# A change to a kernel

A Trainium2 kernel in Tile for eight cores. Each change is traced through the code before it is run; then its result is given, and at the end why.

## The kernel

This version passes the check below.

~~~python
from contextlib import ExitStack
import numpy as np
import ml_dtypes
from concourse import mybir
import concourse.bass as bass
BF = mybir.dt.bfloat16
F16 = mybir.dt.float16
F32 = mybir.dt.float32
U32 = mybir.dt.uint32
ALU = mybir.AluOpType
ACT = mybir.ActivationFunctionType
ALL = ("core_a", "core_b", "hbm")
CAP = 320
NT = 384
def input_shard_spec():
    return {
        "x": (None, ALL, None),
        "ctx_2048": (None, ALL, None),
        "L0_xattn_ssm_kernel": (ALL, None),
        "L0_xattn_D": (ALL,),
        "L0_ffn_w1": (ALL, None, None),
        "L0_ffn_b1": (ALL, None),
        "L0_ffn_w2": (ALL, None, None),
        "L0_ffn_b2": (ALL, None),
    }
def _consts():
    p = np.arange(128)
    return -(p[:, None] >= p[None, :]).astype(np.float32).astype(ml_dtypes.bfloat16)
def _consts16():
    iota = np.broadcast_to(np.arange(1, NT + 1, dtype=np.float32), (128, NT))
    eye = np.eye(128, dtype=np.float32)
    return np.concatenate([eye, iota], axis=1).astype(np.float16)
def _consts32():
    p = np.arange(128, dtype=np.float32)
    last = p % (CAP - 256) + 257
    cols = [p + 1, p + 129, last] + [np.full(128, i, np.float32) for i in range(8)]
    return np.stack(cols, axis=1).astype(np.float32)
def kernel(tc, ins, outs):
    with tc.manual_schedule():
        _body(tc, ins, outs)
def _body(tc, ins, outs):
    nc = tc.nc
    x, ctx = ins["x"], ins["ctx_2048"]
    kern, Dp = ins["L0_xattn_ssm_kernel"], ins["L0_xattn_D"]
    gw, w1, b1, w2, b2 = (ins["L0_ffn_" + k] for k in ("gating_w", "w1", "b1", "w2", "b2"))
    g1, g2 = ins["g_xattn"], ins["g_ffn"]
    out = outs[0]
    G = [list(range(8))]
    V, S, P, PE, SP = nc.vector, nc.scalar, nc.gpsimd, nc.tensor, nc.sync
    cbf = nc.inline_tensor(_consts(), name="cbf")
    c16 = nc.inline_tensor(_consts16(), name="c16")
    c32 = nc.inline_tensor(_consts32(), name="c32")
    with ExitStack() as es:
        sb = es.enter_context(tc.sbuf_pool(name="sb", bufs=1))
        ps = es.enter_context(tc.psum_pool(name="ps", bufs=1))
        def st(shape, dt, name):
            return sb.tile(shape, dt, name=name)
        def pw(shape, dt, name):
            return ps.tile(shape, dt, name=name, tag="w", bufs=4)
        def pz(shape, dt, name, tag):
            return pw(shape, dt, name) if tag == "w" else ps.tile(shape, dt, name=name, tag=tag)
        xs, cs = st([128, 256], BF, "xs"), st([128, 256], BF, "cs")
        ds = st([128, 2], BF, "ds")
        DI = st([128, 2, 128], BF, "DI")
        gs = st([128, 2], BF, "gs")
        K = st([128, 128], BF, "K")
        K16 = st([128, 128 + NT], F16, "K16")
        K32 = st([128, 11], F32, "K32")
        Wg = st([128, 2, 8], F16, "Wg")
        Tw = st([128, 512], BF, "Tw")
        Tw2 = st([128, 512], BF, "Tw2")
        kq = st([1, 2, 256], BF, "kq")
        tgI = st([128, 128], F16, "tgI")
        Wgt = st([128, 2, 8], F16, "Wgt")
        kp = st([1, 2, 256], BF, "kp")
        gt = st([128, 2, 8], BF, "gt")
        W1 = st([128, 2, 1024], BF, "W1")
        W1c = st([128, 2, 1024], BF, "W1c")
        cmb = st([128, 1024], BF, "cmb")
        TD = st([128, 128], BF, "TD")
        W2 = st([128, 8, 256], BF, "W2")
        b1r = st([8, 128], BF, "b1r")
        b2b = st([128, 256], BF, "b2b")
        ones = st([128, 128], BF, "ones")
        I = st([128, 128], BF, "I")
        eps = st([128, 1], F32, "eps")
        mean1 = st([128, 128], BF, "mean1")
        hT = st([128, 8, CAP], BF, "hT")
        dum = ps.tile([128, 512], F32, name="dum", tag="dum")
        wm = st([128, 512], BF, "wm")
        def warm(n, cols=512):
            for _ in range(n):
                PE.matmul(dum[:, 0:cols], wm[:, 0:128], wm[:, 0:cols], start=True, stop=True)
        P.memset(kp[:, :, 0:128], 0.0)
        V.memset(wm[:], 0.0)
        V.memset(ones[:], 1.0)
        S.preload_act_table_set("natural_log_exp_and_others")
        P.dma_start(out=kp[0:1, :, 128:256], in_=kern[:, 0:128].rearrange("(o h) l -> o h l", o=1))
        SP.dma_start(out=xs[:], in_=x[:, :, :].rearrange("b c l -> (b c) l"))
        SP.dma_start(out=cs[:], in_=ctx[:, :, :].rearrange("b c l -> (b c) l"))
        SP.dma_start(out=ds[:], in_=Dp[:].rearrange("(o h) -> o h", o=1).broadcast_to([128, 2]))
        SP.dma_start(out=gt[:], in_=gw[:, :].rearrange("(k p) e -> p k e", p=128))
        kps = kp[0:1, :, :]
        src = bass.AP(tensor=kps.tensor, offset=kps.offset + 128, ap=[list(kps.ap[0]), [-1, 128], [1, 384]])
        SP.dma_start(out=Tw[:, 0:384], in_=src)
        P.dma_start(out=gs[:, 0:1], in_=g1[:].rearrange("(o h) -> o h", o=1).broadcast_to([128, 1]))
        P.affine_select(I[:], ones[:], pattern=[[-1, 128]], compare_op=ALU.is_equal, fill=0.0, base=0, channel_multiplier=1)
        P.dma_start(out=kq[:], in_=kern[:, :].rearrange("(o h) l -> o h l", o=1))
        P.dma_start(out=gs[:, 1:2], in_=g2[:].rearrange("(o h) -> o h", o=1).broadcast_to([128, 1]))
        kqs = kq[0:1, :, :]
        src = bass.AP(tensor=kqs.tensor, offset=kqs.offset + 128, ap=[list(kqs.ap[0]), [-1, 128], [1, 384]])
        SP.dma_start(out=Tw2[:, 0:384], in_=src)
        TA, TB = (t[:].rearrange("p (h w) -> p h w", h=2)[:, :, 0:128] for t in (Tw, Tw2))
        SP.dma_start(out=W1[:], in_=w1[0, :, :].rearrange("(k p) h -> p k h", p=128))
        SP.dma_start(out=K32[:], in_=c32[:, :])
        SP.dma_start(out=K[:], in_=cbf[:, :])
        SP.dma_start(out=K16[:], in_=c16[:, :])
        V.memset(eps[:], 1e-5)
        V.memset(mean1[:], -1.0 / 256.0)
        gf = st([128, 2], F32, "gf")
        tg = st([128, 2], F32, "tg")
        oT = st([128, 2, 128], BF, "oT")
        def gate(k):
            g = slice(k, k + 1)
            V.tensor_scalar(gf[:, g], gf[:, g], 1.0, -0.5, ALU.add, ALU.mult)
            V.reciprocal(gf[:, g], gf[:, g])
            V.tensor_scalar(tg[:, g], gf[:, g], 1.0, None, ALU.add)
        bst = st([128, 6], F32, "bst")
        mv = st([128, 2], F32, "mv")
        rs = st([128, 1], F32, "rs")
        q = st([128, 256], BF, "q")
        cT = st([128, 2, 128], BF, "cT")
        xT = st([128, 2, 128], BF, "xT")
        qT = st([128, 2, 128], BF, "qT")
        def transposes(src_t):
            pt = pw([128, 2, 128], BF, "pt")
            for k in range(2):
                PE.transpose(pt[:, k, :], src_t[:, k * 128 : (k + 1) * 128], I[:])
            return pt
        warm(4)
        V.bn_stats(bst[:], xs[:])
        V.tensor_scalar(gf[:, 0:1], gs[:, 0:1], 30.0, 2.0, ALU.min, ALU.mult)
        S.activation(gf[:, 0:1], gf[:, 0:1], ACT.Exp)
        V.bn_aggr(mv[:], bst[:])
        gate(0)
        P.tensor_tensor(
            DI[:], I[:].unsqueeze(1).broadcast_to([128, 2, 128]), ds[:].unsqueeze(2).broadcast_to([128, 2, 128]), ALU.mult
        )
        mr = st([128, 8, 2], BF, "mr")
        xr = st([128, 8, 256], BF, "xr")
        nrr = st([128, 8, 1], F32, "nrr")
        wr = st([128, 8, 1], F32, "wr")
        PIECES = [(6, 2), (4, 2), (3, 1), (2, 1), (1, 1), (0, 1)]
        NP = len(PIECES)
        sd = [st([128, 8, 32 * n], BF, f"sd{k}") for k, (_, n) in enumerate(PIECES)]
        rv = [st([128, 8, 32 * n], BF, f"rv{k}") for k, (_, n) in enumerate(PIECES)]
        fw = [st([128, 2, 256], BF, f"fw{k}") for k in range(4)]
        fa = [fw[b0 // 2][:, b0 % 2 : b0 % 2 + n, :] for b0, n in PIECES]
        fo = [st([128, 32 * n], BF, f"fo{k}") for k, (_, n) in enumerate(PIECES)]
        xo = [st([128, 32 * n], BF, f"xo{k}") for k, (_, n) in enumerate(PIECES)]
        outs_all = [mr[:], xr[:], nrr[:], wr[:]] + [t[:] for t in rv + fw]
        cc = es.enter_context(tc.collective(replica_groups=G, shared_outs=outs_all, sems=10 + NP))
        def unmix(dst, pt):
            S.copy(dst[:].rearrange("p m (c b) -> p m c b", b=8), pt[:].rearrange("p m (b c) -> p m c b", b=8))
        unmix(cT, transposes(cs))
        S.activation(rs[:], mv[:, 1:2], ACT.Ln, bias=eps[:])
        S.activation(rs[:], rs[:], ACT.Exp, scale=-0.5)
        warm(2)
        ptx = transposes(xs)
        kv = [[st([128, 8, 8, 8], BF, f"kv{m}{h}") for h in range(2)] for m in range(2)]
        cTv = cT[:].rearrange("p m (h i b) -> p m h i b", h=2, b=8)
        def mkkv(m, h, eng):
            a = cTv[:, m, h].unsqueeze(2).broadcast_to([128, 8, 8, 8])
            bq = cTv[:, m, h].unsqueeze(1).broadcast_to([128, 8, 8, 8])
            eng.tensor_tensor(kv[m][h][:], a, bq, ALU.mult)
        mkkv(0, 0, V)
        V.tensor_scalar(q[:], xs[:], mv[:, 0:1], rs[:], ALU.subtract, ALU.mult)
        mkkv(1, 0, P)
        mkkv(0, 1, V)
        mkkv(1, 1, V)
        unmix(xT, ptx)
        unmix(qT, transposes(q))
        V.tensor_tensor(TD[:], TA[:, 0, :], DI[:, 0, :], ALU.add)
        qTv = qT[:].rearrange("p m (h i b) -> p m h i b", h=2, b=8)
        Pm = [st([128, 8, 2, 8, 8], BF, f"Pm{l}") for l in range(2)]
        ysb = [[st([128, 8, 8, 8], BF, f"ysb{l}{h}") for h in range(2)] for l in range(2)]
        own = {(0, 0): 4, (0, 1): 2, (1, 1): 2, (1, 0): 2}
        ytag = {(0, 0): ("x20", "x21"), (0, 1): ("w", "w"), (1, 1): ("w", "w"), (1, 0): ("dum", "w")}
        def rows(l, h, g):
            return slice(0, own[l, h]) if g == 0 else slice(own[l, h], 8)
        def kvf(m, h, r):
            return kv[m][h][:, r].rearrange("p i j b -> p (i j b)")
        def ytiles(l, h):
            y = {g: pz([128, (own[l, h], 8 - own[l, h])[g], 8, 8], F32, f"y{g}", ytag[l, h][g]) for g in (1, 0)}
            return [y[0], y[1]]
        def terms(l, h):
            if l == 0:
                return [(DI[:, h, :], 0), (TA[:, h, :], 0)]
            return ([(DI[:, h, :], 1), (TA[:, h, :], 1)] if h else [(TD[:], 1)]) + [(TB[:, h, :], 0)]
        def conv(l, h, part, y=None):
            y = y or ytiles(l, h)
            todo = terms(l, h)
            for k in part:
                a, m = todo[k]
                for g in range(2):
                    b = kvf(m, h, rows(l, h, g))
                    PE.matmul(y[g][:].rearrange("p i j b -> p (i j b)"), a, b, start=(k == 0), stop=(k == len(todo) - 1))
            return y
        def via_act(l, h, y):
            S.copy(ysb[l][h][:, rows(l, h, 1)], y[1][:])
        def qmul(l, h, g, y):
            r = rows(l, h, g)
            src = y[0][:] if g == 0 else ysb[l][h][:, r]
            qq = qTv[:, l, h, r].unsqueeze(2).broadcast_to([128, r.stop - r.start, 8, 8])
            V.tensor_tensor(Pm[l][:, r, h], src, qq, ALU.mult)
        y00 = conv(0, 0, (0,))
        y01 = conv(0, 1, (0,))
        y11 = conv(1, 1, (0,))
        S.mul(tgI[:], I[:], tg[:, 0:1])
        conv(0, 0, (1,), y00)
        conv(0, 1, (1,), y01)
        cm = dum[:, 0:8]
        PE.matmul(cm[:], mean1[:], gt[:, 0, :], start=True, stop=False)
        PE.matmul(cm[:], mean1[:], gt[:, 1, :], start=False, stop=True)
        ncs = st([128, 8], F32, "ncs")
        conv(1, 1, (1, 2), y11)
        qmul(0, 0, 0, y00)
        via_act(0, 0, y00)
        S.copy(ncs[:], cm[:])
        P.tensor_tensor(Wg[:], gt[:], ncs[:].unsqueeze(1).broadcast_to([128, 2, 8]), ALU.add)
        P.tensor_tensor(Wgt[:], Wg[:], tg[:, 0:1].unsqueeze(2).broadcast_to([128, 2, 8]), ALU.mult)
        qmul(0, 1, 0, y01)
        qmul(0, 0, 1, y00)
        via_act(0, 1, y01)
        x2 = [ps.tile([128, 128], F32, name=f"x2{k}", tag=f"x2{k}") for k in range(2)]
        lg = ps.tile([128, 8], F32, name="lg", tag="lg")
        for l in range(2):
            PE.matmul(x2[l][:], xT[:, l, :], I[:], start=True, stop=False)
            PE.matmul(lg[:], xT[:, l, :], Wg[:, l, :], start=(l == 0), stop=False)
        qmul(1, 1, 0, y11)
        qmul(0, 1, 1, y01)
        via_act(1, 1, y11)
        y10 = conv(1, 0, (0, 1))
        qmul(1, 1, 1, y11)
        qmul(1, 0, 0, y10)
        via_act(1, 0, y10)
        qmul(1, 0, 1, y10)
        xb = st([128, 256], BF, "xb")
        def lhs(l, i):
            return Pm[l][:, i].rearrange("p h j b -> p (h j b)")
        def project(l, steps):
            for what, i in steps:
                if what:
                    PE.matmul(x2[l][:], lhs(l, i), tgI[:], start=False, stop=(i == 7))
                else:
                    PE.matmul(lg[:], lhs(l, i), Wgt[:, l, :], start=False, stop=(l == 1 and i == 7))
        project(0, [(1, i) for i in range(8)] + [(0, i) for i in range(8)])
        S.copy(xb[:, 0:128], x2[0][:])
        project(1, [(w, i) for r in (range(2), range(2, 8)) for w in (0, 1) for i in r])
        cw = []
        for k in range(2):
            c = pw([128, 512], F32, "cw")
            for j in range(2):
                PE.matmul(c[:], mean1[:], W1[:, j, k * 512 : k * 512 + 512], start=(j == 0), stop=(j == 1))
            cw.append(c)
        bst2 = st([128, 2, 6], F32, "bst2")
        mv2 = st([128, 2], F32, "mv2")
        rs2 = st([128, 1], F32, "rs2")
        mx = st([128, 8], F32, "mx")
        ix = st([128, 8], U32, "ix")
        eq = st([128, 8, 2], BF, "eq")
        mk = st([128, 8], F32, "mk")
        io8 = K32[:, 3:11]
        oe = st([128, 3, 256], BF, "oe")
        V.bn_stats(bst2[:, 0, :], xb[:, 0:128])
        V.max(mx[:], lg[:])
        V.max_index(ix[:], mx[:], lg[:])
        V.bn_stats(bst2[:, 1, :], x2[1][:])
        V.tensor_tensor(
            eq[:],
            io8.unsqueeze(2).broadcast_to([128, 8, 2]),
            ix[:, 0:2].unsqueeze(1).broadcast_to([128, 8, 2]),
            ALU.is_equal,
        )
        V.bn_aggr(mv2[:], bst2[:])
        V.tensor_tensor(mk[:], eq[:, :, 0], eq[:, :, 1], ALU.add)
        S.copy(xb[:, 128:256], x2[1][:])
        S.activation(rs2[:], mv2[:, 1:2], ACT.Ln, bias=eps[:])
        S.activation(rs2[:], rs2[:], ACT.Exp, scale=-0.5)
        S.copy(W2[0:1, 0, 0:1], xb[0:1, 255:256])
        SP.dma_start(out=W2[:], in_=w2[0, :, :].rearrange("(k p) d -> p k d", p=128))
        S.copy(cmb[:, 0:512], cw[0][:])
        S.copy(cmb[:, 512:1024], cw[1][:])
        def center(c, eng):
            cc_ = slice(256 * c, 256 * c + 256)
            eng.tensor_tensor(W1c[:, :, cc_], W1[:, :, cc_], cmb[:, cc_].unsqueeze(1).broadcast_to([128, 2, 256]), ALU.add)
        V.tensor_scalar(gf[:, 1:2], gs[:, 1:2], 30.0, 2.0, ALU.min, ALU.mult)
        S.activation(gf[:, 1:2], gf[:, 1:2], ACT.Exp)
        gate(1)
        nb = st([128, 1], F32, "nb")
        E = st([128, 8], F32, "E")
        Sm = st([128, 1], F32, "Sm")
        E2 = st([128, 8], F32, "E2")
        den = st([128, 1], F32, "den")
        wt = st([128, 8, 1], F32, "wt")
        def weights():
            yield V.tensor_tensor(E2[:], E[:], mk[:], ALU.mult)
            yield V.reduce_sum(den[:], E2[:], axis=mybir.AxisListType.X)
            yield V.scalar_tensor_tensor(den[:], Sm[:], 1e-8, den[:], ALU.mult, ALU.add)
            yield V.reciprocal(den[:], den[:])
            yield V.tensor_scalar(wt[:, :, 0], E2[:], den[:], tg[:, 1:2], ALU.mult, ALU.mult)
        a2a, ag = "R p S f -> S p R f", "R p f -> S p R f"
        tok = "R (c b) S f -> S (R c) b f"
        def send(k, dst, src, **kw):
            return cc.remote_dma_broadcast_einops(dst[:], src[:], remote_sem=cc.sems[k], **kw)
        def sendf(k, dst, src, **kw):
            d = dst[:].rearrange("p b l -> p (b l)").rearrange("p (s f) -> p s f", s=8)
            return cc.remote_dma_broadcast_einops(d, src[:], remote_sem=cc.sems[k], local_sem=cc.sems[9 + NP], **kw)
        def recv(k, dst, n):
            cc.wait_inc(cc.sems[k], n, acquire=[dst[:]])
        xrv = xr[:].rearrange("p b (h f) -> p h b f", h=2)
        def sendx(h):
            return cc.remote_dma_broadcast_einops(
                xrv[:, h], xb[:, h * 128 : h * 128 + 128], remote_sem=cc.sems[1 + 3 * h], repeat="R (c b) f -> S (R c) b f", sizes={"b": 8}
            )
        P.dma_start(out=b1r[:], in_=b1[0, :].rearrange("(k p) -> k p", p=128))
        n1 = sendx(0)
        n0 = send(0, mr, eq, rearrange=tok, sizes={"b": 8})
        n2 = send(2, nrr, rs2, repeat="R (c b) f -> S (R c) b f", sizes={"b": 8})
        n4 = sendx(1)
        recv(0, mr, n0)
        I16, IO = K16[:, 0:128], K16[:, 128 : 128 + NT]
        incb = st([128, 8], BF, "incb")
        pe16 = st([128, 8], F16, "pe16")
        pos = st([128, 8], F32, "pos")
        ms = st([128, 8], F32, "ms")
        b1T = st([128, 8], F32, "b1T")
        posB = st([128, 1024], F16, "posB")
        pp = pw([128, 8], F32, "pp")
        V.tensor_tensor_scan(incb[:], mr[:, :, 0], mr[:, :, 1], 0.0, ALU.add, ALU.add)
        for k in range(2):
            PE.matmul(pp[:], K[:], mr[:, :, k], start=(k == 0), stop=False)
        PE.matmul(pp[:], ones[:], incb[:], start=False, stop=True)
        b1p = pw([128, 8], BF, "b1p")
        PE.transpose(b1p[:], b1r[:], I[0:8, 0:8])
        V.tensor_tensor(ms[:], mr[:, :, 0], mr[:, :, 1], ALU.add)
        V.scalar_tensor_tensor(pe16[:], pp[:], 1.0, ms[:], ALU.add, ALU.mult)
        V.scalar_tensor_tensor(pos[:], pp[:], 1.0, ms[:], ALU.add, ALU.mult)
        for hh in range(2):
            pr = ps.tile([128, 512], F32, name="pr", tag=f"x2{hh}")
            for r in range(4):
                rr = hh * 4 + r
                PE.matmul(pr[:, r * 128 : (r + 1) * 128], pe16[:, rr : rr + 1].broadcast_to([128, 128]), I16, start=True, stop=True)
            S.copy(posB[:, hh * 512 : hh * 512 + 512], pr[:])
        for c in range(4):
            center(c, P)
        P.dma_start(out=b2b[:], in_=b2[0:1, :].broadcast_to([128, 256]))
        cc.wait_inc(cc.sems[1], n1, acquire=[xrv[:, 0]])
        recv(2, nrr, n2)
        cc.wait_inc(cc.sems[4], n4, acquire=[xrv[:, 1]])
        wid = [min(CAP, 128 * b + 128) for b in range(8)]
        Dt = [st([128, wid[b]], BF, f"D{b}") for b in range(8)]
        pb = [pw([128, CAP], F32, f"pb{k}") for k in range(2)]
        wsteps = weights()
        order = [7, 6, 5, 4, 3, 2, 0, 1]
        for j, b in enumerate(order):
            V.tensor_scalar(Dt[b][:], IO[:, 0 : wid[b]], pos[:, b : b + 1], nrr[:, b, :], ALU.is_equal, ALU.mult)
        V.tensor_scalar(nb[:], mx[:, 0:1], rs2[:], -1.0, ALU.mult, ALU.mult)
        V.tensor_copy(b1T[:], b1p[:])
        def disp(j, k):
            b = order[j]
            PE.matmul(
                pb[k][:, 0 : wid[b]], xr[:, b, k * 128 : (k + 1) * 128], Dt[b][:], start=(j == 0), stop=(j == 7)
            )
        for k in range(2):
            disp(0, k)
            disp(1, k)
        for j in (2, 3):
            for k in range(2):
                disp(j, k)
        for k in range(2):
            for j in range(4, 8):
                disp(j, k)
        S.activation(E[:], lg[:], ACT.Exp, bias=nb[:], scale=rs2[:], accum_out=Sm[:])
        bT = st([128, 2, CAP], BF, "bT")
        V.tensor_copy(bT[:, 0, :], pb[0][:])
        S.copy(bT[:, 1, :], pb[1][:])
        pid = P.partition_id()
        xrf = xr[:].rearrange("p b l -> p (b l)")
        for k, (b0, n) in enumerate(PIECES):
            P.tensor_copy(xo[k][:], xrf[:, bass.ds(pid * (32 * n) + b0 * 256, 32 * n)])
        CT = st([128, 3, 1024], BF, "CT")
        b2T = st([128, 2], F32, "b2T")
        b2p = pz([128, 2], F32, "b2p", "dum")
        for k in range(2):
            PE.matmul(b2p[:, k : k + 1], b2b[0:1, k * 128 : k * 128 + 128], ones[0:1, 0:1], start=True, stop=True)
        S.copy(b2T[:], b2p[:])
        def chosen(k):
            V.tensor_scalar(CT[:, k, 128 * k :], posB[:, 128 * k :], K32[:, k : k + 1], None, ALU.is_equal)
        next(wsteps)
        chosen(0)
        next(wsteps)
        chosen(2)
        for _ in wsteps:
            pass
        n3 = send(3, wr, wt, rearrange=tok, sizes={"b": 8})
        recv(3, wr, n3)
        hps = {}
        def ffn1(m, k):
            if m not in hps:
                hps[m] = pz([128, CAP], F32, "hp", ("lg", "w", "w", "x20", "x21", "w", "w", "lg")[m])
            PE.matmul(hps[m][:], W1c[:, k, m * 128 : (m + 1) * 128], bT[:, k, :], start=(k == 0), stop=(k == 1))
        def relu(m):
            if m % 2 == 0:
                S.activation(hT[:, m, :], hps[m][:], ACT.Relu, bias=b1T[:, m : m + 1])
            else:
                V.tensor_scalar(hT[:, m, :], hps[m][:], b1T[:, m : m + 1], 0.0, ALU.add, ALU.max)
        for m in range(4):
            ffn1(m, 0)
        for m in range(4):
            ffn1(m, 1)
            relu(m)
        for m in range(4, 8):
            ffn1(m, 0)
            ffn1(m, 1)
            relu(m)
        chosen(1)
        def ffn2(s, ms=range(8), op=None):
            if op is None:
                op = pz([128, 256], F32, "op", ("w", "x21")[s])
            for m in ms:
                PE.matmul(op[:], hT[:, m, s * 128 : (s + 1) * 128], W2[:, m, :], start=(m == 0), stop=(m == 7))
            if ms[-1] == 7:
                V.tensor_tensor(oe[:, s, :], op[:], b2b[:], ALU.add)
            return op
        ffn2(0)
        for d in range(2):
            opT = pz([128, 64], F32, "opT", ("w", "x20")[d])
            for m in range(8):
                PE.matmul(opT[:], W2[:, m, d * 128 : d * 128 + 128], hT[:, m, 256:320], start=(m == 0), stop=(m == 7))
            both = oT[:, d, :].rearrange("p (o f) -> p o f", o=2)
            S.activation(both, opT[:].unsqueeze(1).broadcast_to([128, 2, 64]), ACT.Identity, bias=b2T[:, d : d + 1])
        oq = pz([128, 2, 128], BF, "oq", "dum")
        op1 = ffn2(1, range(0, 5))
        for d in range(2):
            PE.transpose(oq[:, d, :], oT[:, d, :], I[:])
        ffn2(1, range(5, 8), op1)
        S.copy(oe[:, 2, :], oq[:].rearrange("p d f -> p (d f)"))
        cps = {}
        def comb(b, ss):
            use = [s for s in (0, 2, 1) if s <= b]
            if b not in cps:
                cps[b] = pz([128, 256], F32, "cp", ("x21", "dum", "x20", "w", "w", "lg", "w", "w")[b])
            for s in ss:
                if s in use:
                    k = slice(64 * (b % 2), 64 * (b % 2) + 64) if s == 2 else slice(0, 128)
                    PE.matmul(
                        cps[b][:], CT[k, s, b * 128 : (b + 1) * 128], oe[k, s, :], start=(s == use[0]), stop=(s == use[-1])
                    )
        def scale(b):
            k = [i for i, (b0, n) in enumerate(PIECES) if b0 <= b < b0 + n][0]
            j = (b - PIECES[k][0]) * 256
            o = sd[k][:].rearrange("p s f -> p (s f)")[:, j : j + 256]
            if b % 2 == 0:
                S.mul(o, cps[b][:], wr[:, b, :])
            else:
                V.tensor_scalar(o, cps[b][:], wr[:, b, :], None, ALU.mult)
        def total(k):
            fp = pz([128, 32 * PIECES[k][1]], F32, "fp", "w")
            for r in range(8):
                PE.matmul(fp[:], I[:], rv[k][:, r, :], start=(r == 0), stop=(r == 7))
            V.tensor_tensor(fo[k][:], fp[:], xo[k][:], ALU.add)
        def out_piece(k):
            total(k)
            return sendf(5 + NP + PIECES[k][0] // 2, fa[k], fo[k], repeat=ag)
        def give(k):
            n = send(5 + k, rv[k], sd[k], rearrange=a2a, local_sem=cc.sems[9 + NP])
            recv(5 + k, rv[k], n)
        head = (7, 6, 5, 4)
        for ss in ([0], [2]):
            for b in head:
                comb(b, ss)
        for b in head:
            comb(b, [1])
            scale(b)
            if b % 2 == 0:
                give((7 - b) // 2)
        last = [b0 for b0, _ in PIECES]
        for b, s in ((3, 0), (2, 0), (3, 2), (2, 2), (3, 1)):
            comb(b, [s])
        for b in (3, 2, 1, 0):
            comb(b, {3: [], 2: [1]}.get(b, [0, 1]))
            scale(b)
            if b in last:
                give(last.index(b))
        incs = [0] * 4
        for k, (b0, n) in enumerate(PIECES):
            incs[b0 // 2] += out_piece(k)
            if b0 % 2 == 0:
                recv(5 + NP + b0 // 2, fw[b0 // 2], incs[b0 // 2])
        linc = nc.gpsimd.remote_dma_broadcast_local_sem_inc
        cc.wait_inc(cc.sems[9 + NP], 2 * NP * linc, acquire_for_writing=[t[:] for t in sd + fo], block_collective=True)
        for k in (3, 2, 1, 0):
            SP.dma_start(out=out[2 * k : 2 * k + 2, :, :].rearrange("b p l -> p b l"), in_=fw[k][:])
~~~

## The check

Each version is built for the chip and then run in the instruction-level simulator with its race detector on. The run must end, and the outputs must be finite and agree with the reference within bounds. A version can fail by a data race, a semaphore race, a deadlock, NaN or inf, wrong values, a read of memory that it has not written, or a refusal by the build. The simulator fills memory that was never written with NaN and refuses most reads of bytes that still belong to an earlier tile. Tile gives a tile its slot at its first write; tiles of one tag take their slots in the order in which the code first writes them, while other ready work may be reordered; a deadlock over slots is found when the kernel is built.

## Change 1, to the kernel above

~~~diff
--- before.py
+++ after.py
@@ -67,12 +67,10 @@
         K16 = st([128, 128 + NT], F16, "K16")
         K32 = st([128, 11], F32, "K32")
         Wg = st([128, 2, 8], F16, "Wg")
-        Tw = st([128, 512], BF, "Tw")
-        Tw2 = st([128, 512], BF, "Tw2")
-        kq = st([1, 2, 256], BF, "kq")
+        Th = [st([128, 256], BF, f"Th{h}") for h in range(2)]
         tgI = st([128, 128], F16, "tgI")
         Wgt = st([128, 2, 8], F16, "Wgt")
-        kp = st([1, 2, 256], BF, "kp")
+        kp = [st([1, 384], BF, f"kp{h}") for h in range(2)]
         gt = st([128, 2, 8], BF, "gt")
         W1 = st([128, 2, 1024], BF, "W1")
         W1c = st([128, 2, 1024], BF, "W1c")
@@ -91,30 +89,31 @@
         def warm(n, cols=512):
             for _ in range(n):
                 PE.matmul(dum[:, 0:cols], wm[:, 0:128], wm[:, 0:cols], start=True, stop=True)
-        P.memset(kp[:, :, 0:128], 0.0)
+        for h in range(2):
+            V.memset(kp[h][:, 0:128], 0.0)
         V.memset(wm[:], 0.0)
         V.memset(ones[:], 1.0)
         S.preload_act_table_set("natural_log_exp_and_others")
-        P.dma_start(out=kp[0:1, :, 128:256], in_=kern[:, 0:128].rearrange("(o h) l -> o h l", o=1))
+        for h in range(2):
+            P.dma_start(out=kp[h][0:1, 128:384], in_=kern[h : h + 1, :])
+        P.dma_start(out=gs[:, 0:1], in_=g1[:].rearrange("(o h) -> o h", o=1).broadcast_to([128, 1]))
         SP.dma_start(out=xs[:], in_=x[:, :, :].rearrange("b c l -> (b c) l"))
         SP.dma_start(out=cs[:], in_=ctx[:, :, :].rearrange("b c l -> (b c) l"))
         SP.dma_start(out=ds[:], in_=Dp[:].rearrange("(o h) -> o h", o=1).broadcast_to([128, 2]))
         SP.dma_start(out=gt[:], in_=gw[:, :].rearrange("(k p) e -> p k e", p=128))
-        kps = kp[0:1, :, :]
-        src = bass.AP(tensor=kps.tensor, offset=kps.offset + 128, ap=[list(kps.ap[0]), [-1, 128], [1, 384]])
-        SP.dma_start(out=Tw[:, 0:384], in_=src)
-        P.dma_start(out=gs[:, 0:1], in_=g1[:].rearrange("(o h) -> o h", o=1).broadcast_to([128, 1]))
         P.affine_select(I[:], ones[:], pattern=[[-1, 128]], compare_op=ALU.is_equal, fill=0.0, base=0, channel_multiplier=1)
-        P.dma_start(out=kq[:], in_=kern[:, :].rearrange("(o h) l -> o h l", o=1))
-        P.dma_start(out=gs[:, 1:2], in_=g2[:].rearrange("(o h) -> o h", o=1).broadcast_to([128, 1]))
-        kqs = kq[0:1, :, :]
-        src = bass.AP(tensor=kqs.tensor, offset=kqs.offset + 128, ap=[list(kqs.ap[0]), [-1, 128], [1, 384]])
-        SP.dma_start(out=Tw2[:, 0:384], in_=src)
-        TA, TB = (t[:].rearrange("p (h w) -> p h w", h=2)[:, :, 0:128] for t in (Tw, Tw2))
+        for h in range(2):
+            row = kp[h][0:1, :]
+            src = bass.AP(tensor=row.tensor, offset=row.offset + 128, ap=[list(row.ap[0]), [-1, 128], [1, 256]])
+            SP.dma_start(out=Th[h][:], in_=src)
+        TA, TB = ([t[:, k * 128 : k * 128 + 128] for t in Th] for k in range(2))
         SP.dma_start(out=W1[:], in_=w1[0, :, :].rearrange("(k p) h -> p k h", p=128))
         SP.dma_start(out=K32[:], in_=c32[:, :])
         SP.dma_start(out=K[:], in_=cbf[:, :])
         SP.dma_start(out=K16[:], in_=c16[:, :])
+        SP.dma_start(out=gs[:, 1:2], in_=g2[:].rearrange("(o h) -> o h", o=1).broadcast_to([128, 1]))
+        SP.dma_start(out=b1r[:], in_=b1[0, :].rearrange("(k p) -> k p", p=128))
+        SP.dma_start(out=b2b[:], in_=b2[0:1, :].broadcast_to([128, 256]))
         V.memset(eps[:], 1e-5)
         V.memset(mean1[:], -1.0 / 256.0)
         gf = st([128, 2], F32, "gf")
@@ -122,9 +121,12 @@
         oT = st([128, 2, 128], BF, "oT")
         def gate(k):
             g = slice(k, k + 1)
-            V.tensor_scalar(gf[:, g], gf[:, g], 1.0, -0.5, ALU.add, ALU.mult)
-            V.reciprocal(gf[:, g], gf[:, g])
-            V.tensor_scalar(tg[:, g], gf[:, g], 1.0, None, ALU.add)
+            V.tensor_scalar(gf[:, g], gs[:, g], 30.0, 2.0, ALU.min, ALU.mult)
+            S.activation(gf[:, g], gf[:, g], ACT.Exp)
+            yield
+            yield V.tensor_scalar(gf[:, g], gf[:, g], 1.0, -0.5, ALU.add, ALU.mult)
+            yield V.reciprocal(gf[:, g], gf[:, g])
+            yield V.tensor_scalar(tg[:, g], gf[:, g], 1.0, None, ALU.add)
         bst = st([128, 6], F32, "bst")
         mv = st([128, 2], F32, "mv")
         rs = st([128, 1], F32, "rs")
@@ -139,10 +141,7 @@
             return pt
         warm(4)
         V.bn_stats(bst[:], xs[:])
-        V.tensor_scalar(gf[:, 0:1], gs[:, 0:1], 30.0, 2.0, ALU.min, ALU.mult)
-        S.activation(gf[:, 0:1], gf[:, 0:1], ACT.Exp)
         V.bn_aggr(mv[:], bst[:])
-        gate(0)
         P.tensor_tensor(
             DI[:], I[:].unsqueeze(1).broadcast_to([128, 2, 128]), ds[:].unsqueeze(2).broadcast_to([128, 2, 128]), ALU.mult
         )
@@ -165,8 +164,9 @@
         unmix(cT, transposes(cs))
         S.activation(rs[:], mv[:, 1:2], ACT.Ln, bias=eps[:])
         S.activation(rs[:], rs[:], ACT.Exp, scale=-0.5)
+        ptx = transposes(xs)
         warm(2)
-        ptx = transposes(xs)
+        warm(1, 256)
         kv = [[st([128, 8, 8, 8], BF, f"kv{m}{h}") for h in range(2)] for m in range(2)]
         cTv = cT[:].rearrange("p m (h i b) -> p m h i b", h=2, b=8)
         def mkkv(m, h, eng):
@@ -177,10 +177,13 @@
         V.tensor_scalar(q[:], xs[:], mv[:, 0:1], rs[:], ALU.subtract, ALU.mult)
         mkkv(1, 0, P)
         mkkv(0, 1, V)
+        unmix(xT, ptx)
+        gate0 = gate(0)
+        next(gate0)
         mkkv(1, 1, V)
-        unmix(xT, ptx)
+        next(gate0)
         unmix(qT, transposes(q))
-        V.tensor_tensor(TD[:], TA[:, 0, :], DI[:, 0, :], ALU.add)
+        P.tensor_tensor(TD[:], TA[0], DI[:, 0, :], ALU.add)
         qTv = qT[:].rearrange("p m (h i b) -> p m h i b", h=2, b=8)
         Pm = [st([128, 8, 2, 8, 8], BF, f"Pm{l}") for l in range(2)]
         ysb = [[st([128, 8, 8, 8], BF, f"ysb{l}{h}") for h in range(2)] for l in range(2)]
@@ -195,8 +198,8 @@
             return [y[0], y[1]]
         def terms(l, h):
             if l == 0:
-                return [(DI[:, h, :], 0), (TA[:, h, :], 0)]
-            return ([(DI[:, h, :], 1), (TA[:, h, :], 1)] if h else [(TD[:], 1)]) + [(TB[:, h, :], 0)]
+                return [(DI[:, h, :], 0), (TA[h], 0)]
+            return ([(DI[:, h, :], 1), (TA[h], 1)] if h else [(TD[:], 1)]) + [(TB[h], 0)]
         def conv(l, h, part, y=None):
             y = y or ytiles(l, h)
             todo = terms(l, h)
@@ -216,7 +219,6 @@
         y00 = conv(0, 0, (0,))
         y01 = conv(0, 1, (0,))
         y11 = conv(1, 1, (0,))
-        S.mul(tgI[:], I[:], tg[:, 0:1])
         conv(0, 0, (1,), y00)
         conv(0, 1, (1,), y01)
         cm = dum[:, 0:8]
@@ -225,11 +227,14 @@
         ncs = st([128, 8], F32, "ncs")
         conv(1, 1, (1, 2), y11)
         qmul(0, 0, 0, y00)
+        next(gate0)
         via_act(0, 0, y00)
         S.copy(ncs[:], cm[:])
+        qmul(0, 1, 0, y01)
+        next(gate0)
+        S.mul(tgI[:], I[:], tg[:, 0:1])
         P.tensor_tensor(Wg[:], gt[:], ncs[:].unsqueeze(1).broadcast_to([128, 2, 8]), ALU.add)
         P.tensor_tensor(Wgt[:], Wg[:], tg[:, 0:1].unsqueeze(2).broadcast_to([128, 2, 8]), ALU.mult)
-        qmul(0, 1, 0, y01)
         qmul(0, 0, 1, y00)
         via_act(0, 1, y01)
         x2 = [ps.tile([128, 128], F32, name=f"x2{k}", tag=f"x2{k}") for k in range(2)]
@@ -294,9 +299,8 @@
         def center(c, eng):
             cc_ = slice(256 * c, 256 * c + 256)
             eng.tensor_tensor(W1c[:, :, cc_], W1[:, :, cc_], cmb[:, cc_].unsqueeze(1).broadcast_to([128, 2, 256]), ALU.add)
-        V.tensor_scalar(gf[:, 1:2], gs[:, 1:2], 30.0, 2.0, ALU.min, ALU.mult)
-        S.activation(gf[:, 1:2], gf[:, 1:2], ACT.Exp)
-        gate(1)
+        for _ in gate(1):
+            pass
         nb = st([128, 1], F32, "nb")
         E = st([128, 8], F32, "E")
         Sm = st([128, 1], F32, "Sm")
@@ -323,7 +327,6 @@
             return cc.remote_dma_broadcast_einops(
                 xrv[:, h], xb[:, h * 128 : h * 128 + 128], remote_sem=cc.sems[1 + 3 * h], repeat="R (c b) f -> S (R c) b f", sizes={"b": 8}
             )
-        P.dma_start(out=b1r[:], in_=b1[0, :].rearrange("(k p) -> k p", p=128))
         n1 = sendx(0)
         n0 = send(0, mr, eq, rearrange=tok, sizes={"b": 8})
         n2 = send(2, nrr, rs2, repeat="R (c b) f -> S (R c) b f", sizes={"b": 8})
@@ -354,7 +357,6 @@
             S.copy(posB[:, hh * 512 : hh * 512 + 512], pr[:])
         for c in range(4):
             center(c, P)
-        P.dma_start(out=b2b[:], in_=b2[0:1, :].broadcast_to([128, 256]))
         cc.wait_inc(cc.sems[1], n1, acquire=[xrv[:, 0]])
         recv(2, nrr, n2)
         cc.wait_inc(cc.sems[4], n4, acquire=[xrv[:, 1]])
~~~

### Trace

1. The hunks in order.
 - a) `Tw`, `Tw2`, `kq` and `kp [1,2,256]` go. `Th[h] [128,256]` and `kp[h] [1,384]` come in, all bf16 in SBUF.
 - b) The zeroing of `kp` moves from Pool to Vector. The kernel rows load as two Pool DMAs, and two Toeplitz DMAs write `Th[h]`. `TA` and `TB` become lists. The `g1` DMA moves up on Pool, while the `g2`, `b1` and `b2` loads move to SP, early.
 - c) `gate` becomes a generator that also holds the min/mult and the Exp.
 - d) The early gate-0 work is removed from after `bn_stats`.
 - e) `transposes(xs)` moves ahead of the warm-ups, and `warm(1, 256)` is added on bank `dum`.
 - f) `unmix(xT)` moves up, two `next(gate0)` are inserted, and `TD` moves to Pool.
 - g) `terms` indexes lists.
 - h) `S.mul(tgI…)` and `qmul(0,1,0)` move, and two more `next(gate0)` appear.
 - i) `gate(1)` is exhausted by a loop.
 - j) The old late `b1r` and `b2b` loads are removed.

2. Toeplitz indices. Old: `Tw[p,j] = flat[128-p+j]` over `[1,2,256]` with 128 zeros ahead of 128 taps per head. So `TA[p,0,j] = kern[0][j-p]`, zero for j<p. For head 1 the column is 256+j, giving flat[384+j-p], which is head 1's element 128+j-p, hence kern[1][j-p]. `TB` came from `kq`: kern[h][128+j-p].
 New: `Th[h][p,j] = row[128-p+j]`, where row is 128 zeros followed by kern[h][0:256].
 - p=0, j=0: row[128] = tap 0. Old gives tap 0.
 - p=127, j=0: row[1] = 0. Old gives zero.
 - p=64, j=100: row[164] = tap 36 = j-p.
 - For `TB`, column 128+j: row[256+j-p] = tap 128+j-p. At p=0, j=127 this is row[383] = tap 255; at p=127, j=0 it is row[129] = tap 1, as before.
 The index range is 1..383 inside 384 elements, so there is no access past the row.

3. Who writes the bytes of `kp[h]`? `V.memset(kp[h][:, 0:128], 0.0)` writes 0..127 and `P.dma_start(out=kp[h][0:1, 128:384], in_=kern[h : h + 1, :])` writes 128..383. The source is [1,256], since the old `kq [1,2,256]` took `kern[:, :]` whole. Both precede the SP read in the code, and the read is built on `row.tensor` and `row.offset` of that same tile. Does the hand-built pattern hide the dependency? It names the tile's own handle and offset, with reach 1..383, so it overlaps both writers and Tile puts the waits on SP. The source steps stay inside one partition (`[-1,128]`, `[1,256]` after the partition entry of count 1), so the DMA warning in the Trainium skill's DMA page about later dims stepping across partitions does not apply. The destination has 128 partitions of 256 elements, equal in count to the source.

4. `TA, TB = ([...] for k in range(2))`: the outer generator yields two lists, and each inner list is built while k has its value, so k=0 gives columns 0:128 and k=1 gives 128:256. The readers are `TA[h]`, `TB[h]` in `terms` and `TA[0]` in `TD`; no `TA[:, h, :]` is left in the code. Module-level `h` in `_body` is shadowed by the parameters of the inner functions. `rows`, the function, is a different name from `row`. Closed.

5. `gs`, `b1r` and `b2b` on SP. The two columns of `gs` are now written by Pool and SP DMAs with nothing between them. They are disjoint 2-byte columns, and before they were also two unordered DMAs; is there an overlap? Column 0 and column 1 share no byte, so no two accesses meet the same memory. The Trainium skill's DMA page does mention read-modify-write below 512 B as a rate matter; it does not state that a neighbouring byte is rewritten.
 HWDGE cannot cast, per that same page. Do `g2`, `b1`, `b2` need a cast? Their tiles are bf16. The DRAM dtype is not printed; `x`, `D`, `gw`, `w1` and `w2` already reach bf16 tiles through SP, so those are bf16 in DRAM. That `b1`, `b2` and `g2` match is likely but not shown. This is the one refusal risk left open.
 The shapes are those of the old calls: `b1r` [8,128] and `b2b` [128,256]. Both are still written once, ahead of their reads in the `b1p` transpose, `b2p` and `ffn2`.

6. Generator count for gate 0.
 - First `next`: min/mult into `gf`, Exp on Scalar, then the bare `yield`.
 - Second, after `mkkv(1, 1, V)`: add 1, times -0.5.
 - Third, after `qmul(0, 0, 0, y00)`: reciprocal.
 - Fourth, after `qmul(0, 1, 0, y01)`: `tg = gf + 1`.
 Four calls cover four segments, so no StopIteration is raised. The value is 1 - 2/(e^{2g}+1), the former tanh. `S.mul(tgI[:], I[:], tg[:, 0:1])` and the `Wgt` product both follow the fourth `next`, so both read a written `tg`. `for _ in gate(1)` runs every segment, before `weights` reads `tg[:, 1:2]`. `gf` and `tg` are defined above the first call.

7. Could the moved `tgI` be read too early or close a cycle? Its readers are in `project`, far below. On Scalar the order is now `via_act(0,0)`, `ncs`, `tgI`, `via_act(0,1)`. `tgI` waits for Vector's `tg`, which stands behind `qmul(0,1,0)`, which needs `y01`, whose last matmul `conv(0, 1, (1,), y01)` is earlier on PE and waits on no later Scalar work. No cycle.

8. PSUM slots. The tag `w` (4 slots) is first written by: pt(cs), pt(xs), pt(q), y01 twice, y11 twice, y10's g=1. The order among these is unchanged by moving `transposes(xs)`, since the warm-ups write `dum`. The second y01 tile takes pt(cs), released by `unmix(cT…)`. The y11 tiles need pt(xs) and pt(q), released by unmixes earlier in the code. y10's g=1 needs a y01 slot: `qmul(0,1,0)` and `via_act(0,1)` both stand before `conv(1, 0, (0, 1))`. y10's g=0 takes `dum` after `S.copy(ncs[:], cm[:])`, also earlier. x20 and x21 wait on `qmul(0,0,0)` and `via_act(0,0)`, both earlier than `x2`'s first matmul. All releases precede the claims.

9. `warm(1, 256)` writes `dum[:, 0:256]` from `wm`, zeroed already, with start and stop both set. `cm` later starts its own group in that bank with `start=True`, on the same in-order PE queue, so the bits are cleared again. Nothing reads the warm columns.

10. `TD` on Pool: `TD`, `TA[0]` and `DI` are all SBUF bf16, and the instruction is a two-input add, the same form as the Pool product that writes `DI`. `DI` is written by Pool and each partition is read by the core that owns it, so the GPSIMD page's warning about partitions of another core does not bite. The PE reader in `conv(1, 0, …)` follows it.

11. Waits of removed blocks: the old `b1r` and `b2b` loads carried no explicit wait, and the Pool sends keep their order `n1, n0, n2, n4`. SBUF shrinks: 4096 B per partition leave and 2560 B come.

12. Weighing. The riskiest access is the Toeplitz read over `kp[h]`, closed by the two writers covering 0..383 against a reach of 1..383 and by column arithmetic equal to the old. The remaining doubt is the unprinted dtype of `g2`, `b1` and `b2` on HWDGE, a possible refusal with little to support it. The forecast is that the version passes.

Verdict before the run: it passes the check (chance of passing: 90 in 100).

### Result

The version passed the check.

## Why change 1 passed

A near version read memory that it had not written, or went out of bounds:

~~~text
concourse.bass_interp.WorkerFailure: Worker process crashed during simulation: 1 (exit code 1), 2 (exit code 1), 3 (exit code 1), 4 (exit code 1), 5 (exit code 1), 6 (exit code 1), 7 (exit code 1), 8 (exit code 1)
Worker 1 raised RuntimeError: Attempt to read data for sbuf tensor tg_157 (id: 36) accessed memory that's uninitialized
(The other workers' errors are in this exception's `raised`, and on stderr.)
~~~

From that version to this one:

~~~diff
--- before.py
+++ after.py
@@ -231,9 +231,9 @@
         via_act(0, 0, y00)
         S.copy(ncs[:], cm[:])
-        P.tensor_tensor(Wg[:], gt[:], ncs[:].unsqueeze(1).broadcast_to([128, 2, 8]), ALU.add)
-        P.tensor_tensor(Wgt[:], Wg[:], tg[:, 0:1].unsqueeze(2).broadcast_to([128, 2, 8]), ALU.mult)
         qmul(0, 1, 0, y01)
         next(gate0)
         S.mul(tgI[:], I[:], tg[:, 0:1])
+        P.tensor_tensor(Wg[:], gt[:], ncs[:].unsqueeze(1).broadcast_to([128, 2, 8]), ALU.add)
+        P.tensor_tensor(Wgt[:], Wg[:], tg[:, 0:1].unsqueeze(2).broadcast_to([128, 2, 8]), ALU.mult)
         qmul(0, 0, 1, y00)
         via_act(0, 1, y01)
~~~

The place most easily broken is the split of gate 0. `gate` is now a generator, so `tg[:, 0:1]` is written only when the fourth `next(gate0)` runs `V.tensor_scalar(tg[:, g], gf[:, g], 1.0, None, ALU.add)`. Tile orders a read behind the writes that the code issued before it, so a read traced ahead of that call has no writer to wait for.

In this version the fourth call stands after `qmul(0, 1, 0, y01)`, and both readers follow it: `S.mul(tgI[:], I[:], tg[:, 0:1])` and the `Wgt` product on Pool.

The near version differs in two moved lines. There the `Wg` sum and the `Wgt` product stood before `qmul(0, 1, 0, y01)` and the last `next(gate0)`. `Wgt` then read `tg[:, 0:1]` after only three calls, with the reciprocal traced and the add not. The message names `tg_157` as uninitialized, which fits that read; it does not name the instruction, but `Wgt` is the only reader of `tg` moved across the call.

The deciding rule comes from the check's statement, that never-written memory is NaN-filled and reading it fails, together with the code's order.

The Toeplitz rewrite also holds: the read reaches elements 1 to 383 of `kp[h]`, and the memset and DMA write 0 to 383.

On a chip. No chip run of this version is shown, and a pass in the simulator leaves that open.

The trace in hindsight. Step 6 decided it: it counted four `next` calls against four segments and placed both readers of `tg[:, 0:1]` after the fourth. Step 12 ranked the Toeplitz read as riskiest, whereas the near version failed on `tg`.

Step 8 holds in "All releases precede the claims": the y11 tiles are first written by `y11 = conv(1, 1, (0,))`, while the second x20/x21 claim is `x2`; those hold, and `y01 = conv(0, 1, (0,))` claims its two `w` slots as the fourth and fifth tiles, so the first y01 tile takes the unused fourth slot and only the second takes pt(cs), as the step says. The recount therefore leaves the claim standing. Two sentences elsewhere are wrong as worded, without effect on the verdict: step 4 calls `h` module-level, though it is a local of `_body`, and step 9 says that nothing reads the warm columns, though `S.copy(ncs[:], cm[:])` reads columns 0 to 7 of `dum` after the `cm` matmuls have overwritten them.

The pass settles the dtype doubt of step 5: the build accepted the SP loads of `g2`, `b1` and `b2`.

To carry over. When a helper becomes a generator whose segments are spread over the code, count the `next` calls and check that each read of its result is traced after the call that writes it.
